# A change to a kernel

A Trainium2 kernel in raw Bass. Each change is traced through the code before it is run; then its result is given, and at the end why.

## The inputs

The reference program's inputs, by name, type and shape:

~~~text
x: float32 [32, 64, 288]
cond_1152: float32 [32, 288]
L0_cond_P: float32 [288, 64]
L0_cond_W: float32 [2016, 288]
L0_cond_b: float32 [2016]
L1_cond_W_qkv: float32 [288, 864]
L1_cond_b_qkv: float32 [864]
L1_cond_W_proj: float32 [288, 288]
L1_cond_b_proj: float32 [288]
L1_cond_W_fc1: float32 [288, 1152]
L1_cond_b_fc1: float32 [1152]
L1_cond_W_fc2: float32 [1152, 288]
L1_cond_b_fc2: float32 [288]
L1_cond_W_ada: float32 [288, 1728]
L1_cond_b_ada: float32 [1728]
~~~

## The kernel

This version passes the check below. Parts that the changes do not touch are left out, as marked.

~~~python
from contextlib import ExitStack
from math import factorial
import numpy as np
import concourse.bass as bass
from concourse import mybir
ALU = mybir.AluOpType
ACT = mybir.ActivationFunctionType
AX = mybir.AxisListType
F32 = mybir.dt.float32
B, L, C = 32, 64, 288
H, DH = 16, 18
D = 64
FF = 4 * C
KC, NK = 96, C // 96
NP = B // 2
G = 2
NG = NP // G
GT = G * 128
# ... lines 19 to 21 left out
SQUARINGS = 5
TERMS = 5
# ... lines 24 to 26 left out
C_ID = 0
C_ID2 = 128
C_M1 = C_ID2 + 64
C_M2 = C_M1 + 32
C_NGT = C_M2 + 32
C_LE = C_NGT + 64
C_LV = C_LE + 64
C_UP = C_LV + 6 * 64
# ... lines 35 to 42 stand in the diff
    c[i, C_ID + i] = 1
    c[i, C_ID2 + i % 64] = 1
    r, q = np.arange(32)[:, None], np.arange(32)[None, :]
    for p in range(4):
        top = p % 2 == 0
        c[32 * p:32 * p + 32, C_M1:C_M1 + 32] = (q > r) if top else -1.0 * (q < r)
        c[32 * p:32 * p + 32, C_M2:C_M2 + 32] = -1.0 * (q < r) if top else (q > r)
    i, j = np.arange(64)[:, None], np.arange(64)[None, :]
    c[:64, C_NGT:C_NGT + 64] = -1.0 * (i > j)
    c[:64, C_LE:C_LE + 64] = i <= j
    for level in range(6):
        s = 1 << level
        c[:64, C_LV + 64 * level:C_LV + 64 * level + 64] = ((i // s) % 2 == 0) & (j // s == i // s + 1)
    c[:64, C_UP:C_UP + 64] = j > i
# ... lines 57 to 63 stand in the diff
    with ExitStack() as ctx:
        def sb(name, shape):
            return ctx.enter_context(nc.sbuf_tensor(name, shape, F32))
        def sem(name):
            return ctx.enter_context(nc.semaphore(name))
        ps = ctx.enter_context(nc.psum_tensor("ps", [128, 8, 512], F32))
        cst = sb("cst", [128, NCONST])
# ... lines 71 to 75 left out
        wf1 = sb("wf1", [KC, NK, FF])
        wf2 = sb("wf2", [128, NF, C])
        bqs, bks = sb("bqs", [128, 4]), sb("bks", [128, 4])
        bvs, bps, bf2s = sb("bvs", [128, C]), sb("bps", [128, C]), sb("bf2s", [128, C])
        bf1s = sb("bf1s", [128, NF])
# ... lines 81 to 87 stand in the diff
        eT = sb("eT", [KC, NK, B])
        areaA = sb("areaA", [128, NK * NP * 128 + 768])
        xTs = areaA[0:KC, 0:NK * 2048].rearrange("p (k t) -> p k t", k=NK)
        hx = areaA[:, 0:NF * GT].rearrange("p (n t) -> p n t", n=NF)
        hg = areaA[:, NF * GT:2 * NF * GT].rearrange("p (n t) -> p n t", n=NF)
        hs = areaA[:, 2 * NF * GT:3 * NF * GT].rearrange("p (n t) -> p n t", n=NF)
        areaB = sb("areaB", [128, NK * 6 * C])
        wada = areaB[0:KC, :].rearrange("p (k n) -> p k n", k=NK)
        Pm = areaB[:, 0:2048].rearrange("p (r q m) -> p r q m", r=4, q=4)
        Pt = areaB[:, 2048:4096].rearrange("p (r q m) -> p r q m", r=4, q=4)
# ... lines 98 to 104 stand in the diff
        areaD = sb("areaD", [128, 2048])
        Fm = areaD[:, 0:1024].rearrange("p (n j) -> p n j", n=NP)
        Am = areaD[:, 1024:2048].rearrange("p (n j) -> p n j", n=NP)
        Vb = areaD[:, 0:G * 8 * 4 * VW].rearrange("p (g n b v) -> p g n b v", g=G, n=8, b=2)
        oN = areaD[:, 1216 + 0:1216 + G * 2 * 8 * DH].rearrange("p (g b n d) -> p g b n d", g=G, b=2, n=8)
        areaE = sb("areaE", [128, 2048])
        zT = areaE[:, 0:1024].rearrange("p (n t) -> p n t", n=NP)
        wT = areaE[:, 1024:2048].rearrange("p (n t) -> p n t", n=NP)
# ... lines 113 to 131 stand in the diff
        Z, Zt = sb("Z", [D, D]), sb("Zt", [D, D])
        Ztl = sb("Ztl", [D, 6, D])
        X, Xt = sb("X", [D, D]), sb("Xt", [D, D])
        P1, P2 = sb("P1", [D, D]), sb("P2", [D, D])
        tV = sb("tV", [D, D])
        Fq = sb("Fq", [D, 2, D])
        Us = sb("Us", [KC, NK, D])
        Ut = sb("Ut", [128, C])
        hT = sb("hT", [KC, NK, GT])
        xn = sb("xn", [128, G, C])
        st = sb("st", [128, G, 6])
        mv = sb("mv", [128, G, 2])
        ve = sb("ve", [128, G])
        held = sb("held", [1, 1])
# ... lines 146 to 152 stand in the diff
        ld_w, ld_m, ld_f = sem("ld_w"), sem("ld_m"), sem("ld_f")
        s_silu, s_exp = sem("s_silu"), sem("s_exp")
# ... lines 155 to 164 stand in the diff
        a_Q, a_q, a_K, a_k, a_V, a_v = (sem(n) for n in ("a_Q", "a_q", "a_K", "a_k", "a_V", "a_v"))
        a_S, a_mx, a_sub, a_exp, a_PT, a_pt = (sem(n) for n in ("a_S", "a_mx", "a_sub", "a_exp", "a_PT", "a_pt"))
        a_PV, a_rd, a_o, a_OT, a_ot, a_Y, a_y, a_res = (sem(n) for n in (
            "a_PV", "a_rd", "a_o", "a_OT", "a_ot", "a_Y", "a_y", "a_res"))
        s_vz = sem("s_vz")
        m_st, m_rs, m_xn, m_T, m_mod, m_hT = (sem(n) for n in ("m_st", "m_rs", "m_xn", "m_T", "m_mod", "m_hT"))
        m_F, m_sq, m_hx, m_in, m_th, m_g = (sem(n) for n in ("m_F", "m_sq", "m_hx", "m_in", "m_th", "m_g"))
        m_Y, m_y, m_res, m_out = (sem(n) for n in ("m_Y", "m_y", "m_res", "m_out"))
        out_t = out.rearrange("(n t) c -> t n c", t=128)
# ... lines 174 to 182 stand in the diff
            sp.dma_start(wada, Wada).then_inc(ld_ada, 16)
            sp.dma_start(bac[:], bada_col).then_inc(ld_ada, 16)
# ... lines 185 to 191 stand in the diff
            for b in range(2):
                for half in range(2):
                    at = 64 * b + 32 * half
                    sp.dma_start(Fm[at:at + 32], rows[b]).then_inc(ld_f, 16)
            with sp.Fori(0, NG) as u:
                sp.wait_ge(m_res, 2 * u + 2)
                sp.dma_start(out_t[:, bass.ds(G * u, G)], xs[:, bass.ds(G * u, G)]).then_inc(m_out, 16)
            sp.wait_ge(m_out, 16 * NG)
        @block.gpsimd
        def _(pool):
            for t, src in ((wq, Wq), (wk, Wk), (wv, Wv), (wp, Wp), (bqs, bq), (bks, bk), (bvs, bv), (bps, bp)):
# ... lines 203 to 213 stand in the diff
            def shift(mod, done, n, which, g):
                pool.wait_ge(mod, n)
                pool.tensor_tensor(hT[:].rearrange("p k (b t) -> p k b t", b=4),
                                   hT[:].rearrange("p k (b t) -> p k b t", b=4),
                                   adaT[:, which, :, bass.ds(4 * g, 4)].unsqueeze(3).broadcast_to([KC, NK, 4, L]),
                                   ALU.add).then_inc(done, 1)
            def residual(yready, done, n, g, gate):
                pool.wait_ge(yready, n)
                pool.tensor_tensor(tp[:], tp[:], gate[:, bass.ds(G * g, G)], ALU.mult).then_inc(done, 1)
                pool.wait_ge(done, 2 * n - 1)
                pool.tensor_tensor(xs[:, bass.ds(G * g, G)], xs[:, bass.ds(G * g, G)], tp[:], ALU.add).then_inc(done, 1)
# ... lines 225 to 250 left out
            with pool.Fori(1, NG - 1) as u:
                mstep(u, True, True)
            mstep(NG - 1, True, False)
            residual(m_y, m_res, NG, NG - 1, gate_m)
        @block.scalar
# ... lines 256 to 267 stand in the diff
                    nc.scalar.activation(kT[:, c], ps[:, 6 + c // 2, 256 * (c % 2):256 * (c % 2) + 256],
                                         ACT.Identity, bias=bks[:, c:c + 1]).then_inc(a_k, 1)
            def ot_out(n):
                act.wait_ge(a_OT, n)
                for g in range(G):
                    for q in range(2):
                        src = ps[0:72, 6 + g, :].rearrange("p (b q h t) -> p q h b t", b=2, q=2, h=2)[:, q]
                        nc.scalar.activation(oT[:, g, q].rearrange("p h (b t) -> p h b t", b=2), src,
                                             ACT.Copy).then_inc(a_ot, 1)
# ... lines 277 to 280 left out
            def pt_out(n):
                for r in range(4):
                    act.wait_ge(a_PT, 4 * n - 3 + r)
                    nc.scalar.activation(Pt[:, r].rearrange("p q m -> p (q m)"), ps[:, r, :], ACT.Copy).then_inc(a_pt, 1)
# ... lines 285 to 299 left out
            def mstep(u):
# ... lines 301 to 307 left out
                nc.scalar.activation(hs, hs, ACT.Tanh, scale=GELU_C).then_inc(m_th, 1)
# ... lines 309 to 311 left out
        def _(dve):
            v = nc.vector
            count = [0]
            def link(ins):
# ... lines 316 to 373 stand in the diff
            v.tensor_copy(Vn[:], ps[0:KC, 0, 0:NK * D].rearrange("p (k d) -> p k d", k=NK)).then_inc(s_dv, 1)
            link(v.tensor_scalar(tV[:], AT[:, 0:D], tauc[:, 0:1], None, ALU.mult))
            dve.wait_ge(s_pe, 2)
            link(v.tensor_scalar(Z[:], ps[0:D, 1, 0:D], tauc[:, 0:1], None, ALU.mult))
            link(v.tensor_tensor(Z[:], Z[:], cst[0:D, C_UP:C_UP + D], ALU.mult))
            v.tensor_tensor(Zl[:], Z[:].unsqueeze(1).broadcast_to([D, 6, D]),
                            cst[0:D, C_LV:C_LV + 384].rearrange("p (l j) -> p l j", l=6), ALU.mult).then_inc(s_dv, 1)
            dve.wait_ge(s_pe, 3)
            v.tensor_copy(Ztl[:], ps[0:D, 2, 0:384].rearrange("p (l j) -> p l j", l=6)).then_inc(s_dv, 1)
            v.tensor_tensor(X[:], i64, Zl[:, 0], ALU.subtract).then_inc(s_dv, 1)
            dve.wait_ge(s_dv, 3)
            v.tensor_tensor(Xt[:], i64, Ztl[:, 0], ALU.subtract).then_inc(s_dv, 1)
            for level in range(1, 6):
                dve.wait_ge(s_pe, 3 + 2 * level - 1)
                v.tensor_copy(P1[:], ps[0:D, 0, 0:D]).then_inc(s_dv, 1)
                v.tensor_copy(P2[:], ps[0:D, 0, D:2 * D]).then_inc(s_dv, 1)
                dve.wait_ge(s_pe, 3 + 2 * level)
                v.tensor_tensor(X[:], X[:], ps[0:D, 1, 0:D], ALU.subtract).then_inc(s_dv, 1)
                v.tensor_tensor(Xt[:], Xt[:], ps[0:D, 1, D:2 * D], ALU.subtract).then_inc(s_dv, 1)
            dve.wait_ge(s_pe, 14)
            v.tensor_copy(Fq[:, 0], ps[0:D, 2, 0:D]).then_inc(s_dv, 1)
            v.tensor_copy(Fq[:, 1], ps[0:D, 2, 0:D]).then_inc(s_dv, 1)
            dve.wait_ge(s_pe, 15)
            v.tensor_tensor(Us[:, 0], cst[0:KC, C_ID:C_ID + D], ps[0:KC, 3, 0:D], ALU.subtract).then_inc(s_dv, 1)
            v.tensor_scalar(Us[:, 1:3], ps[0:KC, 3, D:3 * D].rearrange("p (k d) -> p k d", k=2), -1.0, None,
                            ALU.mult).then_inc(s_dv, 1)
# ... lines 400 to 473 stand in the diff
            for h in range(2):
                dve.wait_ge(s_w, h + 1)
                v.tensor_scalar(wT[:, 8 * h:8 * h + 8], ps[:, 6 + h, :].rearrange("p (n t) -> p n t", n=8),
                                0.5, None, ALU.mult).then_inc(s_ws, 1)
            dve.wait_ge(ld_x, 16)
            for n in range(NP):
                dve.wait_ge(s_xr, n + 1)
                v.tensor_tensor(xs[:, n], xs[:, n], ps[:, n % 4, 0:C], ALU.add).then_inc(s_xrs, 1)
            v.memset(areaD[:, 0:G * 8 * 4 * VW], 0.0).then_inc(s_vz, 1)
# ... lines 483 to 487 left out
            dve.wait_ge(s_xrs, NP)
            def stats(stat, rstd, xnd, n, g):
                for t in range(G):
                    v.bn_stats(st[:, t], xs[:, bass.ds(G * g + t, 1)].rearrange("p a c -> p (a c)")).then_inc(stat[1], 1)
# ... lines 492 to 496 left out
                v.tensor_scalar(ve[:], mv[:, :, 1], LN_EPS, None, ALU.add).then_inc(stat[0], 1)
                dve.wait_ge(rstd, n)
                for t in range(G):
                    v.tensor_scalar(xn[:, t], xs[:, bass.ds(G * g + t, 1)].rearrange("p a c -> p (a c)"),
                                    mv[:, t, 0:1], rs[:, t:t + 1], ALU.subtract, ALU.mult).then_inc(xnd, 1)
            def scale(T, mod, n, which, g):
                dve.wait_ge(T, n)
                src = ps[0:KC, 4:6, :].rearrange("p b n -> p (b n)")[:, 0:NK * GT].rearrange(
                    "p (k b t) -> p k b t", k=NK, b=4)
                v.tensor_tensor(hT[:].rearrange("p k (b t) -> p k b t", b=4), src,
                                adaT[:, which, :, bass.ds(4 * g, 4)].unsqueeze(3).broadcast_to([KC, NK, 4, L]),
                                ALU.mult).then_inc(mod, 1)
            def q_out(n):
                dve.wait_ge(a_Q, n)
                for c in range(4):
                    v.tensor_scalar(qT[:, c], ps[:, 4 + c // 2, 256 * (c % 2):256 * (c % 2) + 256], bqs[:, c:c + 1],
                                    float(DH) ** -0.5, ALU.add, ALU.mult).then_inc(a_q, 1)
            def v_out(n):
                dve.wait_ge(a_V, n)
                for g in range(G):
                    for b in range(2):
                        at = slice(64 * b, 64 * b + 64)
                        v.tensor_tensor(
                            Vb[at, g, :, b].rearrange("p n (h v) -> p n h v", v=VW)[:, :, :, 0:DH],
                            ps[at, 6 + g, 0:C].rearrange("p (n h d) -> p n h d", n=8, h=2),
                            bvs[at, :].rearrange("p (n h d) -> p n h d", n=8, h=2), ALU.add).then_inc(a_v, 1)
            def maxima(n):
# ... lines 524 to 527 left out
                for r in range(4):
                    v.tensor_tensor(Pm[:, r].rearrange("p q (b m) -> p (q b) m", m=L), ps[:, r, :].rearrange("p (q m) -> p q m", m=L),
                                    mx[:, 8 * r:8 * r + 8].unsqueeze(2).broadcast_to([128, 8, L]),
                                    ALU.subtract).then_inc(a_sub, 1)
            def norm(n):
                for g in range(G):
                    dve.wait_ge(a_PV, 2 * n - 1 + g)
                    for h in range(2):
                        at = slice(64 * h, 64 * h + 64)
                        src = ps[at, 4 + 2 * g:6 + 2 * g, 0:304].rearrange("p q (r b v) -> p q r b v", r=4, b=2)
                        v.reciprocal(rden[at, 2 * g:2 * g + 2], src[:, :, :, :, h * VW + DH]).then_inc(a_rd, 1)
                    dve.wait_ge(a_rd, 4 * n - 2 + 2 * g)
                    for h in range(2):
                        at = slice(64 * h, 64 * h + 64)
                        for q in range(2):
                            src = ps[at, 4 + 2 * g + q, 0:304].rearrange("p (r b v) -> p r b v", r=4, b=2)
# ... lines 544 to 548 left out
            def proj_out(Y, y, res, n, bank, bias, half):
                dve.wait_ge(res, 2 * n - 2)
                for t in range(G):
                    dve.wait_ge(Y, G * n - 1 + t)
                if half is None:
                    v.tensor_tensor(tp[:], ps[:, bank:bank + 2, 0:C], bias[:].unsqueeze(1).broadcast_to([128, G, C]),
                                    ALU.add).then_inc(y, 1)
                else:
                    v.scalar_tensor_tensor(out=tp[:], in0=ps[:, bank:bank + 2, 0:C], scalar=half,
                                           in1=bias[:].unsqueeze(1).broadcast_to([128, G, C]),
                                           op0=ALU.mult, op1=ALU.add).then_inc(y, 1)
            A_ST = (a_st, dch2 := sem("a_bn"))
# ... lines 561 to 587 left out
            M_ST = (m_st, sem("m_bn"))
            stats(M_ST, m_rs, m_xn, 1, 0)
            scale(m_T, m_mod, 1, 3, 0)
            def mstep(u, prev, nxt):
# ... lines 592 to 597 left out
                v.tensor_scalar(hs[:], hs[:], GELU_A, 1.0, ALU.mult, ALU.add).then_inc(m_in, 1)
                dve.wait_ge(m_in, 2 * u + 1)
                dve.wait_ge(m_hx, 9 * u + 9)
                v.tensor_tensor(hs[:], hs[:], hx[:], ALU.mult).then_inc(m_in, 1)
# ... lines 602 to 606 left out
                v.scalar_tensor_tensor(out=hg[:], in0=hs[:], scalar=1.0, in1=hx[:], op0=ALU.add,
                                       op1=ALU.mult).then_inc(m_g, 1)
# ... lines 609 to 611 left out
            with dve.Fori(1, NG - 1) as u:
                mstep(u, True, True)
            mstep(NG - 1, True, False)
            proj_out(m_Y, m_y, m_res, NG, 6, bf2s, 0.5)
        @block.tensor
# ... lines 617 to 628 stand in the diff
                    for k in range(NK):
                        col = part * C + c * KC
                        ins = mm(ps[0:KC, 4, 32 * (NK * a + c):32 * (NK * a + c) + 32], wada[:, k, col:col + KC],
                                 sT[:, k], k == 0, k == NK - 1)
# ... lines 633 to 658 stand in the diff
            pe.wait_ge(s_dv, 1)
            for k in range(NK):
                ins = mm(ps[0:D, 1, 0:D], Vn[:, k], Vn[:, k], k == 0, k == NK - 1)
            ins.then_inc(s_pe, 1)
            pe.wait_ge(s_dv, 2)
            for level in range(6):
                ins = nc.tensor.transpose(ps[0:D, 2, D * level:D * level + D], Zl[:, level], i64)
            ins.then_inc(s_pe, 1)
            for level in range(1, 6):
                pe.wait_ge(s_dv, 5 + 4 * (level - 1))
                mm(ps[0:D, 0, 0:D], Ztl[:, level], X[:])
                mm(ps[0:D, 0, D:2 * D], Zl[:, level], Xt[:]).then_inc(s_pe, 1)
                pe.wait_ge(s_dv, 5 + 4 * (level - 1) + 2)
                mm(ps[0:D, 1, 0:D], Xt[:], P1[:])
                mm(ps[0:D, 1, D:2 * D], X[:], P2[:]).then_inc(s_pe, 1)
            pe.wait_ge(s_dv, 25)
            mm(ps[0:D, 2, 0:D], Xt[:], tV[:]).then_inc(s_pe, 1)
# ... lines 676 to 709 stand in the diff
                    for k in range(NK):
# ... lines 711 to 717 stand in the diff
                    for b in range(2):
                        at = slice(64 * b, 64 * b + 64)
                        ins = mm(ps[at, 6 + h, L * (n % 8):L * (n % 8) + L], Bm[at, n], zT[at, n])
                ins.then_inc(s_w, 1)
            for n in range(NP):
# ... lines 723 to 725 left out
                for b in range(2):
                    at = slice(64 * b, 64 * b + 64)
                    ins = mm(ps[at, n % 4, 0:C], wT[at, n], Ut[at])
                ins.then_inc(s_xr, 1)
            def turn(xnd, T, n):
                pe.wait_ge(xnd, G * n)
# ... lines 732 to 748 left out
            def scores(n):
                pe.wait_ge(a_q, 4 * n)
                pe.wait_ge(a_k, 4 * n)
                for t in range(G):
                    for q in range(2):
                        for b in range(2):
                            tok = slice(128 * t + 64 * b, 128 * t + 64 * b + 64)
                            at = 256 * t + 128 * q + 64 * b
# ... lines 757 to 865 left out
def kernel(x, cond_1152, L0_cond_P, L0_cond_W, L0_cond_b, L1_cond_W_qkv, L1_cond_b_qkv, L1_cond_W_proj,
# ... lines 867 to 871 left out
    def rep(a, n):
        return np.tile(np.asarray(a)[None], (n,) + (1,) * np.asarray(a).ndim)
# ... lines 874 to 883 left out
    fold_b = np.zeros((32, D), np.float32)
    for r in range(32):
        for c in range(D):
            if c != r:
                k = packed[r, c] if c > r else packed[32 + c, 32 + r]
                fold_w[r, c], fold_b[r, c] = Wr[k], br[k]
    Wqkv, bqkv = np.asarray(L1_cond_W_qkv), np.asarray(L1_cond_b_qkv)
    bada = np.asarray(L1_cond_b_ada).reshape(6, C)
    arrays = {
        "x": tokens,
        "xT": chunks(tokens.T),
# ... lines 895 to 904 stand in the diff
        "bk": heads(bqkv[None, C:2 * C]).reshape(4, 128).T,
        "Wv": chunks(Wqkv[:, 2 * C:]),
        "bv": rep(bqkv[2 * C:], 128),
        "Wp": np.asarray(L1_cond_W_proj).reshape(2, 4, 2, DH, C).transpose(1, 3, 0, 2, 4).reshape(72, 4, C),
        "bp": rep(L1_cond_b_proj, 128),
        "Wf1": chunks(np.asarray(L1_cond_W_fc1)),
# ... lines 911 to 926 left out
~~~

## The check

Each version is built for the chip and then run in the instruction-level simulator with its race detector on. The run must end, and the outputs must be finite and agree with the reference within bounds. A version can fail by a data race, a semaphore race, a deadlock, NaN or inf, wrong values, a read of memory that it has not written, or a refusal by the build. The simulator fills memory that was never written with NaN and refuses most reads of bytes that still belong to an earlier tile.

## Change 1, to the kernel above

~~~diff
--- before.py
+++ after.py
@@ -35,8 +35,17 @@
 C_EYE = C_UP + 64
 C_TINY = C_EYE + C
 C_HALF = C_TINY + 1
-C_ONE = C_HALF + 2
-NCONST = C_ONE + 1
+C_4I = C_HALF + 2
+C_2I = C_4I + 128
+C_N2I = C_2I + 128
+C_ONES = C_N2I + 128
+NCONST = C_ONES + B
+E_STAGES = 1 + (TERMS - 1) + 1 + SQUARINGS
+E_FIRST = 20
+QR_STEPS = 1 + 32 * 13 + 32 * 12 - 1
+FOLD_AT = 11
+def E_ACT(stage, q):
+    return 3 * (q + 1) if stage == 0 else 12 + 4 * (stage - 1) + q + 1
 def constants():
     c = np.zeros((128, NCONST), np.float32)
     i = np.arange(128)
@@ -57,7 +66,9 @@
     c[:64, C_EYE:C_EYE + C] = np.eye(64, C)
     c[:, C_TINY] = 1e-30
     c[:, C_HALF:C_HALF + 2] = -0.5
-    c[:, C_ONE] = 1
+    for at, value in ((C_4I, 4), (C_2I, 2), (C_N2I, -2)):
+        c[np.arange(128), at + np.arange(128)] = value
+    c[:, C_ONES:] = 1
     return c
 def cond_block_kernel(nc, x, xT, condT, PT_, Wfold, bfold, Wada, bada_col, bada_gate, Wq, Wk, bq, bk,
                       Wv, bv, Wp, bp, Wf1, bf1, Wf2, bf2, consts, scratch, out):
@@ -81,7 +92,7 @@
         gate_a = sb("gate_a", [128, NP, C])
         adaT = sb("adaT", [KC, 4, NK, B])
         bac = sb("bac", [KC, 4, NK])
-        bag = sb("bag", [B, 2, C])
+        bag = sb("bag", [1, 2, C])
         gates = sb("gates", [B, 2, C])
         cT = sb("cT", [KC, NK, B])
         sT = sb("sT", [KC, NK, B])
@@ -98,7 +109,7 @@
         oT = areaB[0:72, 4096:5120].rearrange("p (g q h t) -> p g q h t", g=G, q=2, h=2)
         areaC = sb("areaC", [128, NK * 2048 + 2048])
         wfold = areaC[0:KC, 0:NK * 2048].rearrange("p (k n) -> p k n", k=NK)
-        bfs = areaC[0:B, NK * 2048:NK * 2048 + 2048]
+        bfs = areaC[0:1, NK * 2048:NK * 2048 + 2048]
         gate_m = areaC[:, 0:NP * C].rearrange("p (n c) -> p n c", n=NP)
         XY = areaC[:, NP * C:NP * C + 2048].rearrange("p (n s j) -> p n s j", n=NP, s=2)
         Bm = areaC[:, NP * C + 2048:NP * C + 3072].rearrange("p (n j) -> p n j", n=NP)
@@ -113,19 +124,16 @@
         qT = areaE[:, 0:1024].rearrange("p (c t) -> p c t", c=4)
         kT = areaE[:, 1024:2048].rearrange("p (c t) -> p c t", c=4)
         vB = areaD[0:B, :]
-        sel = areaE[0:B, :]
         Ft = areaE[:, 0:1024].rearrange("p (n j) -> p n j", n=NP)
         cI = areaE[:, 1024:1664].rearrange("p (k s j) -> p k s j", k=TERMS, s=2)
         Zl = areaE[0:D, 1664:2048].rearrange("p (l j) -> p l j", l=6)
-        AT_ = sb("AT_", [128, C])
-        AT = AT_[0:D, :]
-        scr = sb("scr", [D, C])
-        selj = sb("selj", [128, D])
+        AT = sb("AT", [D, C])
+        tp = sb("tp", [128, G, C])
+        bc = tp[0:D, 0]
+        scr = tp[0:D, 1]
         TAU = sb("TAU", [D, D])
-        q_G_, q_al, q_m = sb("q_G_", [128, 1]), sb("q_al", [D, 1]), sb("q_m", [D, 1])
-        q_sq, q_sg, q_nb = sb("q_sq", [D, 1]), sb("q_sg", [D, 1]), sb("q_nb", [D, 1])
-        q_w, q_den, q_rd = sb("q_w", [D, 1]), sb("q_den", [D, 1]), sb("q_rd", [D, 1])
-        q_G = q_G_[0:D, :]
+        q_G, q_m, q_sg, q_se = (sb(n, [D, 1]) for n in ("q_G", "q_m", "q_sg", "q_se"))
+        q_sq, q_nb, q_w, q_den = (sb(n, [D, 1]) for n in ("q_sq", "q_nb", "q_w", "q_den"))
         q_t1, q_cf = sb("q_t1", [D, 1]), sb("q_cf", [D, 1])
         tauc = sb("tauc", [D, 1])
         Vn = sb("Vn", [KC, NK, D])
@@ -146,7 +154,6 @@
         rs = sb("rs", [128, G])
         mx = sb("mx", [128, 32])
         rden = sb("rden", [128, 4, 4, 2])
-        tp = sb("tp", [128, G, C])
         ident = cst[:, C_ID:C_ID + 128]
         i64 = cst[0:D, C_ID:C_ID + D]
         ld_c, ld_v, ld_ada, ld_q, ld_x, ld_xt = (sem(n) for n in ("ld_c", "ld_v", "ld_ada", "ld_q", "ld_x", "ld_xt"))
@@ -155,10 +162,10 @@
         s_vps, s_vsb, s_bounce = sem("s_vps"), sem("s_vsb"), sem("s_bounce")
         s_ada, s_adas, s_gps, s_gsb = sem("s_ada"), sem("s_adas"), sem("s_gps"), sem("s_gsb")
         s_gbc, s_gbs = sem("s_gbc"), sem("s_gbs")
-        s_zero = sem("s_zero")
-        s_sel, s_bc, q_dve, s_sig, q_act = (sem(n) for n in ("s_sel", "s_bc", "q_dve", "s_sig", "q_act"))
+        q_ch, q_sig, q_act = sem("q_ch"), sem("q_sig"), sem("q_act")
+        s_b1, s_ft, s_mk, s_ci, e_h, e_sum = (sem(n) for n in ("s_b1", "s_ft", "s_mk", "s_ci", "e_h", "e_sum"))
         s_pe, s_dv = sem("s_pe"), sem("s_dv")
-        s_am, e_pe, e_dv = sem("s_am"), sem("e_pe"), sem("e_dv")
+        s_am, e_pe, e_act = sem("s_am"), sem("e_pe"), sem("e_act")
         s_z, s_zs, s_w, s_ws, s_xr, s_xrs = (sem(n) for n in ("s_z", "s_zs", "s_w", "s_ws", "s_xr", "s_xrs"))
         dch = sem("dch")
         a_st, a_rs, a_xn, a_T, a_mod, a_hT = (sem(n) for n in ("a_st", "a_rs", "a_xn", "a_T", "a_mod", "a_hT"))
@@ -174,9 +181,9 @@
         block = ctx.enter_context(nc.Block())
         @block.sync
         def _(sp):
+            sp.dma_start(AT[:], PT_).then_inc(ld_q, 16)
+            sp.dma_start(cst[:], consts).then_inc(ld_q, 16)
             sp.dma_start(cT[:], condT).then_inc(ld_c, 16)
-            sp.dma_start(AT, PT_).then_inc(ld_q, 16)
-            sp.dma_start(cst[:], consts).then_inc(ld_q, 16)
             for h in range(2):
                 sp.dma_start(wfold[:, :, 1024 * h:1024 * h + 1024], Wfold[:, :, 1024 * h:1024 * h + 1024]).then_inc(ld_v, 16)
             sp.dma_start(bfs, bfold).then_inc(ld_v, 16)
@@ -185,7 +192,7 @@
             sp.dma_start(bag[:], bada_gate).then_inc(ld_ada, 16)
             sp.dma_start(xTs, xT).then_inc(ld_xt, 16)
             sp.dma_start(xs[:], x.rearrange("(n t) c -> t n c", t=128)).then_inc(ld_x, 16)
-            sp.wait_ge(s_vsb, 1)
+            sp.wait_ge(s_vsb, 4)
             sp.dma_start(scratch, vB).then_inc(s_bounce, 16)
             sp.wait_ge(s_bounce, 16)
             rows = scratch.rearrange("(n b) (r j) -> b r n j", b=2, j=D)
@@ -203,11 +210,41 @@
                 pool.dma_start(t[:], src).then_inc(ld_w, 16)
             for t, src in ((wf1, Wf1), (wf2, Wf2), (bf1s, bf1), (bf2s, bf2)):
                 pool.dma_start(t[:], src).then_inc(ld_m, 16)
+            pool.wait_ge(ld_ada, 48)
+            for a in (1, 3):
+                pool.tensor_scalar(bac[:, a], bac[:, a], 1.0, None, ALU.add).then_inc(s_b1, 1)
             pool.wait_ge(ld_q, 32)
-            with pool.Fori(0, D) as j:
-                pool.wait_ge(s_bc, j)
-                pool.wait_ge(s_sig, j)
-                pool.tensor_copy(selj[0:D], cst[0:D, bass.ds(C_ID + j, 1)].to_broadcast([D, D])).then_inc(s_sel, 1)
+            pool.wait_ge(ld_f, 64)
+            m1 = cst[:, C_M1:C_M1 + 32].unsqueeze(1).broadcast_to([128, NP, 32])
+            m2 = cst[:, C_M2:C_M2 + 32].unsqueeze(1).broadcast_to([128, NP, 32])
+            t1, t2 = XY[:, :, 0, 0:32], XY[:, :, 1, 0:32]
+            pool.tensor_tensor(t1, Fm[:, :, 0:32], m1, ALU.mult).then_inc(s_mk, 1)
+            pool.wait_ge(s_ft, 1)
+            pool.tensor_tensor(t2, Ft[:, :, 0:32], m2, ALU.mult).then_inc(s_mk, 1)
+            pool.wait_ge(s_mk, 2)
+            for b in range(2):
+                top, low = slice(64 * b, 64 * b + 32), slice(64 * b + 32, 64 * b + 64)
+                pool.tensor_tensor(Am[top, :, 0:32], t1[top], t2[top], ALU.add).then_inc(s_am, 1)
+                pool.wait_ge(s_am, 4 * b + 1)
+                pool.tensor_copy(Am[top, :, 32:64], Fm[top, :, 32:64]).then_inc(s_am, 1)
+                pool.wait_ge(s_am, 4 * b + 2)
+                pool.tensor_scalar(Am[low, :, 0:32], Ft[low, :, 32:64], -1.0, None, ALU.mult).then_inc(s_am, 1)
+                pool.wait_ge(s_am, 4 * b + 3)
+                pool.tensor_tensor(Am[low, :, 32:64], t1[low], t2[low], ALU.add).then_inc(s_am, 1)
+                pool.wait_ge(s_am, 4 * b + 4)
+            for k in range(TERMS):
+                for s in range(2):
+                    coef = float((-1) ** k / factorial(2 * k + s))
+                    pool.tensor_scalar(cI[:, k, s], cst[:, C_ID2:C_ID2 + D], coef, None, ALU.mult).then_inc(s_ci, 1)
+            pool.wait_ge(s_ci, 2 * TERMS)
+            for q in range(4):
+                pool.wait_ge(e_act, 3 * q + 3)
+                pool.tensor_tensor(XY[:, 4 * q:4 * q + 4], XY[:, 4 * q:4 * q + 4],
+                                   cI[:, TERMS - 1].unsqueeze(1).broadcast_to([128, 4, 2, D]), ALU.add).then_inc(e_h, 1)
+            for q in range(4):
+                pool.wait_ge(e_act, E_ACT(E_STAGES - 1, q))
+                pool.tensor_tensor(Bm[:, 4 * q:4 * q + 4], XY[:, 4 * q:4 * q + 4, 0], XY[:, 4 * q:4 * q + 4, 1],
+                                   ALU.add).then_inc(e_sum, 1)
             def rstd(stat, done, n):
                 pool.wait_ge(stat, n)
                 pool.tensor_tensor(rs[:], ve[:], cst[:, C_HALF:C_HALF + G], ALU.pow).then_inc(done, 1)
@@ -256,12 +293,59 @@
         def _(act):
             act.wait_ge(ld_c, 16)
             nc.scalar.activation(eT[:], cT[:], ACT.Exp, scale=-1.0).then_inc(s_exp, 1)
+            def skew_out(n):
+                act.wait_ge(s_vps, n + 1)
+                nc.scalar.activation(vB[:, 512 * n:512 * n + 512], ps[0:B, n, :], ACT.Copy,
+                                     scale=1.0 / (1 << SQUARINGS)).then_inc(s_vsb, 1)
+            def ada_out(a):
+                if a == 0:
+                    act.wait_ge(s_ada, 1)
+                    act.wait_ge(s_b1, 2)
+                for k in range(NK):
+                    at = 32 * (NK * a + k)
+                    nc.scalar.activation(adaT[:, a, k], ps[0:KC, 4, at:at + 32], ACT.Identity,
+                                         bias=bac[:, a, k:k + 1]).then_inc(s_adas, 1)
+            def gates_out():
+                act.wait_ge(s_gps, 1)
+                nc.scalar.activation(gates[:], ps[0:B, 5:7, 0:C], ACT.Copy).then_inc(s_gsb, 1)
+            def gate_out(n):
+                act.wait_ge(s_gbc, n + 1)
+                nc.scalar.activation((gate_a if n < NP else gate_m)[:, n % NP], ps[:, 4 + n % 4, 0:C],
+                                     ACT.Copy).then_inc(s_gbs, 1)
+            def exp_out(stage, q):
+                act.wait_ge(e_pe, 4 * stage + q + 1)
+                src = ps[:, q, :].rearrange("p (n s j) -> p n s j", n=4, s=2)
+                quarter = slice(4 * q, 4 * q + 4)
+                if stage == 0:
+                    src = ps[:, q, 0:4 * D].rearrange("p (n j) -> p n j", n=4)
+                    nc.scalar.activation(Bm[:, quarter], src, ACT.Copy).then_inc(e_act, 1)
+                    for s in range(2):
+                        coef = float((-1) ** TERMS / factorial(2 * TERMS + s))
+                        nc.scalar.activation(XY[:, quarter, s], src, ACT.Copy, scale=coef).then_inc(e_act, 1)
+                elif stage == TERMS - 1:
+                    nc.scalar.activation(XY[:, quarter], src, ACT.Copy, scale=2.0).then_inc(e_act, 1)
+                elif stage == TERMS:
+                    src = ps[:, q, 0:4 * D].rearrange("p (n j) -> p n j", n=4)
+                    nc.scalar.activation(XY[:, quarter, 1], src, ACT.Copy, scale=-1.0).then_inc(e_act, 1)
+                else:
+                    nc.scalar.activation(XY[:, quarter], src, ACT.Copy).then_inc(e_act, 1)
             act.wait_ge(ld_q, 32)
-            with act.Fori(0, D) as j:
-                act.wait_ge(s_sig, j + 1)
-                act.wait_ge(q_dve, 13 * j)
-                nc.scalar.activation(q_sq[:], ps[0:D, 7, 0:1], ACT.Sqrt, scale=4.0).then_inc(q_act, 1)
-                nc.scalar.activation(q_sg[:], ps[0:D, 7, 0:1], ACT.Identity, bias=cst[0:D, C_TINY:C_TINY + 1]).then_inc(q_act, 1)
+            for j in range(D):
+                act.wait_ge(q_sig, j + 1)
+                rows = slice(0, D) if j < 32 else slice(32, D)
+                nc.scalar.activation(q_sq[rows], q_sg[rows], ACT.Sqrt, scale=4.0).then_inc(q_act, 1)
+                if 3 <= j < 7:
+                    skew_out(j - 3)
+                if 7 <= j < 9:
+                    ada_out(2 * (j - 7))
+                    ada_out(2 * (j - 7) + 1)
+                if j == 8:
+                    gates_out()
+                for n in range(3 * (j - 9), min(3 * (j - 8), 2 * NP)):
+                    if n >= 0:
+                        gate_out(n)
+                if j >= E_FIRST and j < E_FIRST + 4 * E_STAGES:
+                    exp_out((j - E_FIRST) // 4, (j - E_FIRST) % 4)
             def k_out(n):
                 act.wait_ge(a_K, n)
                 for c in range(4):
@@ -316,58 +400,57 @@
                 count[0] += 1
                 ins.then_inc(dch, 1)
                 dve.wait_ge(dch, count[0])
-            for t in (AT_, selj, q_G_):
-                v.memset(t[D:128, :], 0.0).then_inc(s_zero, 1)
             dve.wait_ge(s_exp, 1)
             link(v.tensor_scalar(eT[:], eT[:], 1.0, None, ALU.add))
             link(v.reciprocal(eT[:], eT[:]))
             v.tensor_tensor(sT[:], eT[:], cT[:], ALU.mult).then_inc(s_silu, 1)
-            dve.wait_ge(s_vps, 1)
-            dve.wait_ge(ld_v, 48)
-            v.tensor_tensor(vB, ps[0:B, 0:4, :].rearrange("p b n -> p (b n)"), bfs, ALU.add).then_inc(s_vsb, 1)
-            dve.wait_ge(s_ada, 1)
-            dve.wait_ge(ld_ada, 48)
-            link(v.tensor_tensor(adaT[:], ps[0:KC, 4, 0:384].rearrange("p (a k b) -> p a k b", a=4, k=NK),
-                                 bac[:].unsqueeze(3).broadcast_to([KC, 4, NK, B]), ALU.add))
-            v.tensor_scalar(adaT[:, 1], adaT[:, 1], 1.0, None, ALU.add).then_inc(s_adas, 1)
-            v.tensor_scalar(adaT[:, 3], adaT[:, 3], 1.0, None, ALU.add).then_inc(s_adas, 1)
+            steps = [0]
+            def qr(ins):
+                steps[0] += 1
+                ins.then_inc(q_ch, 1)
+                return steps[0]
+            v.memset(TAU[:], 0.0).then_inc(q_ch, 1)
+            steps[0] = 1
             dve.wait_ge(ld_q, 32)
-            v.tensor_copy(sel.rearrange("p (b t) -> p b t", t=L),
-                          cst[0:B, C_ID:C_ID + B].unsqueeze(2).broadcast_to([B, B, L])).then_inc(s_gsb, 1)
-            dve.wait_ge(s_gps, 1)
-            v.tensor_tensor(gates[:], ps[0:B, 5:7, 0:C], bag[:], ALU.add).then_inc(s_gsb, 1)
-            for n in range(2 * NP):
-                dve.wait_ge(s_gbc, n + 1)
-                v.tensor_copy((gate_a if n < NP else gate_m)[:, n % NP], ps[:, n % 4, 0:C]).then_inc(s_gbs, 1)
-            dve.wait_ge(ld_q, 32)
-            with dve.Fori(0, D) as j:
-                bc = ps[0:D, 6, 0:C]
-                bj = ps[0:D, 6, bass.ds(j, 1)]
-                aj = AT[:, bass.ds(j, 1)]
-                dve.wait_ge(s_bc, j + 1)
-                v.tensor_tensor_reduce(out=scr[:], in0=AT, in1=bc, scale=1.0, scalar=0.0, op0=ALU.mult,
-                                       op1=ALU.add, accum_out=q_G).then_inc(q_dve, 1)
-                v.tensor_scalar(q_al[:], bj, 1.0, None, ALU.mult).then_inc(q_dve, 1)
-                v.tensor_scalar(q_m[:], bj, 0.0, -0.5, ALU.is_ge, ALU.add).then_inc(q_dve, 1)
-                dve.wait_ge(q_dve, 13 * j + 3)
-                v.tensor_scalar(bj, bj, 0.0, None, ALU.mult).then_inc(q_dve, 1)
-                dve.wait_ge(q_act, 2 * j + 1)
-                v.tensor_scalar(q_nb[:], q_m[:], q_sq[:, 0:1], None, ALU.mult).then_inc(q_dve, 1)
-                dve.wait_ge(q_dve, 13 * j + 5)
-                v.tensor_scalar(q_w[:], aj, q_nb[:, 0:1], q_G[:, 0:1], ALU.mult, ALU.add).then_inc(q_dve, 1)
-                dve.wait_ge(q_act, 2 * j + 2)
-                v.tensor_scalar(q_den[:], q_al[:], q_nb[:, 0:1], q_sg[:, 0:1], ALU.mult, ALU.add).then_inc(q_dve, 1)
-                dve.wait_ge(q_dve, 13 * j + 7)
-                v.reciprocal(q_rd[:], q_den[:]).then_inc(q_dve, 1)
-                v.tensor_scalar(q_t1[:], cst[0:D, bass.ds(C_ID + j, 1)], q_nb[:, 0:1], None, ALU.mult).then_inc(q_dve, 1)
-                dve.wait_ge(q_dve, 13 * j + 9)
-                v.tensor_scalar(aj, aj, cst[0:D, bass.ds(C_LE + j, 1)], q_t1[:, 0:1], ALU.mult, ALU.add).then_inc(q_dve, 1)
-                v.tensor_scalar(q_cf[:], q_w[:], q_rd[:, 0:1], cst[0:D, bass.ds(C_NGT + j, 1)], ALU.mult, ALU.mult).then_inc(q_dve, 1)
-                dve.wait_ge(q_dve, 13 * j + 11)
-                v.scalar_tensor_tensor(out=AT, in0=bc, scalar=q_cf[:, 0:1], in1=AT, op0=ALU.mult,
-                                       op1=ALU.add).then_inc(q_dve, 1)
-                v.tensor_scalar(TAU[:, bass.ds(j, 1)], q_rd[:], 1.0, None, ALU.mult).then_inc(q_dve, 1)
-            dve.wait_ge(q_dve, 13 * D)
+            updated = 1
+            for j in range(D):
+                rows = slice(0, D) if j < 32 else slice(32, D)
+                a, tail = AT[rows], bc[rows]
+                dve.wait_ge(q_ch, updated)
+                for at in ((0, 32) if j < 32 else (32,)):
+                    src = slice(32 * (j // 32), 32 * (j // 32) + 32)
+                    n = qr(v.stream_shuffle(bc[at:at + 32, j:C], AT[src, j:C], [j % 32] * 32))
+                dve.wait_ge(q_ch, n)
+                qr_sq = v.tensor_tensor_reduce(out=scr[rows, j:C], in0=tail[:, j:C], in1=tail[:, j:C], scale=1.0, scalar=0.0,
+                                               op0=ALU.mult, op1=ALU.add, accum_out=q_sg[rows])
+                qr_sq.then_inc(q_sig, 1)
+                dve.wait_ge(q_sig, j + 1)
+                dots = qr(v.tensor_tensor_reduce(out=scr[rows, j:C], in0=a[:, j:C], in1=tail[:, j:C], scale=1.0, scalar=0.0,
+                                                 op0=ALU.mult, op1=ALU.add, accum_out=q_G[rows]))
+                qr(v.tensor_scalar(q_se[rows], q_sg[rows], 1e-30, None, ALU.max))
+                half = qr(v.tensor_scalar(q_m[rows], tail[:, j:j + 1], 0.0, -0.5, ALU.is_ge, ALU.add))
+                dve.wait_ge(q_ch, half)
+                dve.wait_ge(q_act, j + 1)
+                n = qr(v.tensor_scalar(q_nb[rows], q_m[rows], q_sq[rows, 0:1], None, ALU.mult))
+                dve.wait_ge(q_ch, n)
+                n = qr(v.tensor_scalar(q_den[rows], tail[:, j:j + 1], q_nb[rows, 0:1], q_se[rows, 0:1], ALU.mult, ALU.add))
+                w = qr(v.tensor_scalar(q_w[rows], a[:, j:j + 1], q_nb[rows, 0:1], q_G[rows, 0:1], ALU.mult, ALU.add))
+                dve.wait_ge(q_ch, n)
+                n = qr(v.reciprocal(TAU[rows, j:j + 1], q_den[rows]))
+                t1 = qr(v.tensor_scalar(q_t1[rows], cst[rows, C_ID + j:C_ID + j + 1], q_nb[rows, 0:1], None, ALU.mult))
+                dve.wait_ge(q_ch, n)
+                n = qr(v.tensor_scalar(q_cf[rows], q_w[rows], TAU[rows, j:j + 1], cst[rows, C_NGT + j:C_NGT + j + 1],
+                                       ALU.mult, ALU.mult))
+                dve.wait_ge(q_ch, n)
+                if j < D - 1:
+                    updated = qr(v.scalar_tensor_tensor(out=a[:, j + 1:C], in0=tail[:, j + 1:C], scalar=q_cf[rows, 0:1],
+                                                        in1=a[:, j + 1:C], op0=ALU.mult, op1=ALU.add))
+                qr(v.tensor_scalar(a[:, j:j + 1], a[:, j:j + 1], cst[rows, C_LE + j:C_LE + j + 1], q_t1[rows, 0:1],
+                                   ALU.mult, ALU.add))
+                if j == FOLD_AT:
+                    dve.wait_ge(ld_f, 64)
+                    v.transpose(Ft.rearrange("p n j -> p (n j)"), Fm.rearrange("p n j -> p (n j)")).then_inc(s_ft, 1)
+            dve.wait_ge(q_ch, steps[0])
             link(v.tensor_tensor_reduce(out=scr[:, 0:D], in0=TAU[:], in1=i64, scale=1.0, scalar=0.0, op0=ALU.mult,
                                         op1=ALU.add, accum_out=tauc[:]))
             dve.wait_ge(s_pe, 1)
@@ -400,74 +483,6 @@
             v.tensor_scalar(Ut[:], ps[:, 4, 0:C], -1.0, None, ALU.mult).then_inc(s_dv, 1)
             dve.wait_ge(s_dv, 30)
             v.tensor_tensor(Ut[:, 0:D], Ut[:, 0:D], cst[:, C_ID2:C_ID2 + D], ALU.add).then_inc(s_dv, 1)
-            for k in range(TERMS):
-                for s in range(2):
-                    coef = float((-1) ** k / factorial(2 * k + s))
-                    v.tensor_scalar(cI[:, k, s], cst[:, C_ID2:C_ID2 + D], coef, None, ALU.mult).then_inc(e_dv, 1)
-            dve.wait_ge(ld_f, 64)
-            scaled = 1.0 / (1 << SQUARINGS)
-            link(v.tensor_scalar(Fm[:], Fm[:], scaled, None, ALU.mult))
-            link(v.transpose(Ft.rearrange("p n j -> p (n j)"), Fm.rearrange("p n j -> p (n j)")))
-            m1 = cst[:, C_M1:C_M1 + 32].unsqueeze(1).broadcast_to([128, NP, 32])
-            m2 = cst[:, C_M2:C_M2 + 32].unsqueeze(1).broadcast_to([128, NP, 32])
-            link(v.tensor_tensor(XY[:, :, 0, 0:32], Fm[:, :, 0:32], m1, ALU.mult))
-            link(v.tensor_tensor(XY[:, :, 1, 0:32], Ft[:, :, 0:32], m2, ALU.mult))
-            link(v.tensor_tensor(XY[:, :, 0, 32:64], XY[:, :, 0, 0:32], XY[:, :, 1, 0:32], ALU.add))
-            for b in range(2):
-                top, low = slice(64 * b, 64 * b + 32), slice(64 * b + 32, 64 * b + 64)
-                v.tensor_copy(Am[top, :, 0:32], XY[top, :, 0, 32:64]).then_inc(s_am, 1)
-                v.tensor_copy(Am[top, :, 32:64], Fm[top, :, 32:64]).then_inc(s_am, 1)
-                v.tensor_scalar(Am[low, :, 0:32], Ft[low, :, 32:64], -1.0, None, ALU.mult).then_inc(s_am, 1)
-                v.tensor_copy(Am[low, :, 32:64], XY[low, :, 0, 32:64]).then_inc(s_am, 1)
-            dve.wait_ge(s_am, 8)
-            base = 2 * TERMS
-            hv = lambda t, h: t[:, 8 * h:8 * h + 8]
-            pb = lambda h: ps[:, 2 * h:2 * h + 2, :].rearrange("p b n -> p (b n)")
-            for h in range(2):
-                dve.wait_ge(e_pe, h + 1)
-                v.tensor_copy(hv(Bm, h), pb(h)[:, 0:512].rearrange("p (n j) -> p n j", n=8)).then_inc(e_dv, 1)
-                dve.wait_ge(e_dv, base + 4 * h + 1)
-                for s in range(2):
-                    k = TERMS
-                    coef = float((-1) ** k / factorial(2 * k + s))
-                    v.tensor_scalar(hv(XY, h)[:, :, s], hv(Bm, h), coef, None, ALU.mult).then_inc(e_dv, 1)
-                dve.wait_ge(e_dv, base + 4 * h + 3)
-                v.tensor_tensor(hv(XY, h), hv(XY, h), cI[:, TERMS - 1].unsqueeze(1).broadcast_to([128, 8, 2, D]),
-                                ALU.add).then_inc(e_dv, 1)
-            base += 8
-            n_pe = 2
-            for k in range(TERMS - 2, 0, -1):
-                for h in range(2):
-                    n_pe += 1
-                    dve.wait_ge(e_pe, n_pe)
-                    v.tensor_tensor(hv(XY, h), pb(h).rearrange("p (n s j) -> p n s j", n=8, s=2),
-                                    cI[:, k].unsqueeze(1).broadcast_to([128, 8, 2, D]), ALU.add).then_inc(e_dv, 1)
-            base += 2 * (TERMS - 2)
-            for h in range(2):
-                n_pe += 1
-                dve.wait_ge(e_pe, n_pe)
-                v.tensor_scalar(hv(XY, h), pb(h).rearrange("p (n s j) -> p n s j", n=8, s=2), 2.0, None,
-                                ALU.mult).then_inc(e_dv, 1)
-            base += 2
-            for h in range(2):
-                n_pe += 1
-                dve.wait_ge(e_pe, n_pe)
-                v.scalar_tensor_tensor(out=hv(XY, h)[:, :, 1], in0=hv(Am, h), scalar=2.0,
-                                       in1=pb(h)[:, 0:512].rearrange("p (n j) -> p n j", n=8),
-                                       op0=ALU.mult, op1=ALU.subtract).then_inc(e_dv, 1)
-            base += 2
-            for k in range(SQUARINGS):
-                for h in range(2):
-                    n_pe += 1
-                    dve.wait_ge(e_pe, n_pe)
-                    p4 = pb(h).rearrange("p (n s j) -> p n s j", n=8, s=2)
-                    for s in range(2):
-                        v.scalar_tensor_tensor(out=hv(XY, h)[:, :, s], in0=hv(XY, h)[:, :, s],
-                                               scalar=4.0 if s == 0 else 2.0, in1=p4[:, :, s],
-                                               op0=ALU.mult, op1=ALU.add).then_inc(e_dv, 1)
-            base += 4 * SQUARINGS
-            dve.wait_ge(e_dv, base)
-            v.tensor_tensor(Bm[:], XY[:, :, 0], XY[:, :, 1], ALU.add).then_inc(e_dv, 1)
             for h in range(2):
                 dve.wait_ge(s_z, h + 1)
                 v.tensor_copy(zT[:, 8 * h:8 * h + 8], ps[:, 4 + h, :].rearrange("p (n t) -> p n t", n=8)).then_inc(s_zs, 1)
@@ -617,12 +632,14 @@
         def _(pe):
             def mm(out_, lhsT, rhs, first=True, last=True):
                 return nc.tensor.matmul(out_, lhsT, rhs, start=first, stop=last)
+            ones = cst[0:1, C_ONES:C_ONES + B]
+            pe.wait_ge(ld_q, 32)
             pe.wait_ge(s_silu, 1)
             pe.wait_ge(ld_v, 48)
             for n in range(4):
                 for k in range(NK):
-                    ins = mm(ps[0:B, n, :], sT[:, k], wfold[:, k, 512 * n:512 * n + 512], k == 0, k == NK - 1)
-            ins.then_inc(s_vps, 1)
+                    mm(ps[0:B, n, :], sT[:, k], wfold[:, k, 512 * n:512 * n + 512], k == 0, False)
+                mm(ps[0:B, n, :], ones, bfs[:, 512 * n:512 * n + 512], False, True).then_inc(s_vps, 1)
             pe.wait_ge(ld_ada, 48)
             for a, part in enumerate((0, 1, 3, 4)):
                 for c in range(NK):
@@ -633,26 +650,57 @@
             ins.then_inc(s_ada, 1)
             for n, part in enumerate((2, 5)):
                 for k in range(NK):
-                    ins = mm(ps[0:B, 5 + n, 0:C], sT[:, k], wada[:, k, part * C:part * C + C], k == 0, k == NK - 1)
+                    mm(ps[0:B, 5 + n, 0:C], sT[:, k], wada[:, k, part * C:part * C + C], k == 0, False)
+                ins = mm(ps[0:B, 5 + n, 0:C], ones, bag[:, n], False, True)
             ins.then_inc(s_gps, 1)
-            pe.wait_ge(s_gsb, 2)
-            pe.wait_ge(s_vsb, 1)
-            pe.wait_ge(ld_q, 32)
+            pe.wait_ge(s_gsb, 1)
+            pe.wait_ge(s_adas, 4 * NK)
             for n in range(2 * NP):
                 if n >= 4:
                     pe.wait_ge(s_gbs, n - 3)
                 p = n % NP
-                mm(ps[:, n % 4, 0:C], sel[:, 128 * p:128 * p + 128], gates[:, n // NP]).then_inc(s_gbc, 1)
-            pe.wait_ge(s_zero, 3)
-            with pe.Fori(0, D) as j:
-                pe.wait_ge(s_sel, j + 1)
-                pe.wait_ge(q_dve, 13 * j)
-                mm(ps[0:D, 6, 0:C], selj[:], AT_[:]).then_inc(s_bc, 1)
-                pe.wait_ge(q_dve, 13 * j + 1)
-                pe.wait_ge(q_act, 2 * j)
-                mm(ps[0:D, 7, 0:1], selj[:], q_G_[:]).then_inc(s_sig, 1)
-            pe.wait_ge(q_dve, 13 * D)
+                for b in range(2):
+                    one = cst[0:B, C_ID + 2 * p + b:C_ID + 2 * p + b + 1].broadcast_to([B, L])
+                    ins = mm(ps[64 * b:64 * b + 64, 4 + n % 4, 0:C], one, gates[:, n // NP])
+                ins.then_inc(s_gbc, 1)
+            def product(left, right, width, q, added):
+                for lhs, rhs, out_ in added:
+                    nc.tensor.matmul(out_, lhs, rhs, start=rhs is added[0][1], stop=False, skip_group_check=True)
+                for n in range(4):
+                    for b in range(2):
+                        at = slice(64 * b, 64 * b + 64)
+                        ins = nc.tensor.matmul(ps[at, q, width * n:width * n + width], left[at, 4 * q + n],
+                                               right[at, 4 * q + n], start=not added and n == 0, stop=True,
+                                               skip_group_check=True)
+                ins.then_inc(e_pe, 1)
+            pe.wait_ge(s_am, 8)
+            pe.wait_ge(s_vsb, 4)
+            for stage in range(E_STAGES):
+                for q in range(4):
+                    bank = ps[:, q, :].rearrange("p (n s j) -> p n s j", n=4, s=2)
+                    mine = slice(4 * q, 4 * q + 4)
+                    if stage == 0:
+                        product(Am, Am, D, q, [])
+                        continue
+                    if stage == 1:
+                        pe.wait_ge(e_h, q + 1)
+                    else:
+                        pe.wait_ge(e_act, E_ACT(stage - 1, q))
+                    if stage < TERMS:
+                        k = TERMS - 1 - stage
+                        added = [] if k == 0 else [
+                            (ident, cI[:, k].unsqueeze(1).broadcast_to([128, 4, 2, D]), bank)]
+                        product(Bm, XY, 2 * D, q, added)
+                    elif stage == TERMS:
+                        product(Am, XY[:, :, 1], D, q,
+                                [(cst[:, C_N2I:C_N2I + 128], Am[:, mine], ps[:, q, 0:4 * D].rearrange("p (n j) -> p n j", n=4))])
+                    else:
+                        product(XY[:, :, 0], XY, 2 * D, q,
+                                [(cst[:, C_4I:C_4I + 128], XY[:, mine, 0], bank[:, :, 0]),
+                                 (cst[:, C_2I:C_2I + 128], XY[:, mine, 1], bank[:, :, 1])])
+            pe.wait_ge(q_ch, QR_STEPS)
             pe.wait_ge(s_gbs, 2 * NP)
+            pe.wait_ge(e_act, E_ACT(E_STAGES - 1, 3))
             for k in range(NK):
                 ins = nc.tensor.transpose(ps[0:KC, 0, D * k:D * k + D], AT[:, KC * k:KC * k + KC], i64)
             ins.then_inc(s_pe, 1)
@@ -676,34 +724,8 @@
             pe.wait_ge(s_dv, 27)
             for k in range(NK):
                 mm(ps[0:KC, 3, D * k:D * k + D], AT[:, KC * k:KC * k + KC], Fq[:, 0])
-            mm(ps[:, 4, 0:C], Fq[:].rearrange("p a b -> p (a b)"), AT).then_inc(s_pe, 1)
-            def products(left, right, width, h):
-                for n in range(8):
-                    for b in range(2):
-                        at = slice(64 * b, 64 * b + 64)
-                        o = ps[at, 2 * h + n * width // 512, n * width % 512:n * width % 512 + width]
-                        ins = mm(o, left[at, 8 * h + n], right[at, 8 * h + n])
-                ins.then_inc(e_pe, 1)
-            done = 2 * TERMS
-            pe.wait_ge(s_am, 8)
+            mm(ps[:, 4, 0:C], Fq[:].rearrange("p a b -> p (a b)"), AT[:]).then_inc(s_pe, 1)
             pe.wait_ge(s_dv, 31)
-            for h in range(2):
-                products(Am, Am, D, h)
-            for k in range(TERMS - 2, -1, -1):
-                for h in range(2):
-                    pe.wait_ge(e_dv, done + (4 * h + 4 if k == TERMS - 2 else h + 1))
-                    products(Bm, XY, 2 * D, h)
-                done += 8 if k == TERMS - 2 else 2
-            for h in range(2):
-                pe.wait_ge(e_dv, done + h + 1)
-                products(Am, XY[:, :, 1], D, h)
-            done += 2
-            for k in range(SQUARINGS):
-                for h in range(2):
-                    pe.wait_ge(e_dv, done + (h + 1 if k == 0 else 2 * h + 2))
-                    products(XY[:, :, 0], XY, 2 * D, h)
-                done += 2 if k == 0 else 4
-            done += 4
             pe.wait_ge(ld_xt, 16)
             for h in range(2):
                 for b in range(2):
@@ -711,7 +733,7 @@
                         rhs = xTs[:, k].rearrange("p (n b t) -> p b n t", b=2, t=L)[:, b, 8 * h:8 * h + 8]
                         ins = mm(ps[64 * b:64 * b + 64, 4 + h, :], Us[:, k], rhs, k == 0, k == NK - 1)
                 ins.then_inc(s_z, 1)
-            pe.wait_ge(e_dv, done + 1)
+            pe.wait_ge(e_sum, 4)
             for h in range(2):
                 pe.wait_ge(s_zs, h + 1)
                 for n in range(8 * h, 8 * h + 8):
@@ -895,10 +917,10 @@
         "condT": chunks(np.asarray(cond_1152).T),
         "PT": np.asarray(L0_cond_P).T,
         "Wfold": chunks(fold_w.reshape(2048, C).T),
-        "bfold": rep(fold_b.reshape(2048), B),
+        "bfold": fold_b.reshape(1, 2048),
         "Wada": chunks(np.asarray(L1_cond_W_ada)),
         "bada_col": bada[[0, 1, 3, 4]].reshape(4, NK, KC).transpose(2, 0, 1),
-        "bada_gate": rep(bada[[2, 5]], B),
+        "bada_gate": bada[[2, 5]][None],
         "Wq": chunks(heads(Wqkv[:, 0:C])),
         "Wk": chunks(heads(Wqkv[:, C:2 * C])),
         "bq": heads(bqkv[None, 0:C]).reshape(4, 128).T,
~~~

### Trace

1. Hunks in order.
- Constants: `C_ONE` becomes `C_4I`, `C_2I`, `C_N2I`, `C_ONES`; stage counts and `E_ACT` are added.
- `bag` and `bfs` shrink to one partition. `sel`, `selj`, `AT_` go; `bc` and `scr` become views of `tp`.
- Semaphores: `q_dve`, `e_dv`, `s_zero`, `s_sel`, `s_bc`, `s_sig` out; `q_ch`, `q_sig`, `e_act`, `e_h`, `e_sum`, `s_b1`, `s_ft`, `s_mk`, `s_ci` in.
- Sync: DMA order, and `s_vsb` 4.
- Pool: `bac` plus one, mask work into `Am`, `cI`, two steps of the exponential.
- Scalar: PSUM evacuation of banks 0 to 7 between square roots.
- Vector: the QR unrolled with `stream_shuffle`; the exponential removed.
- Tensor: bias matmuls, gates in banks 4 to 7, exponential in banks 0 to 3 before the QR ends.
- Host: unreplicated biases.

2. QR counts. For j below 32: two shuffles, dots, `q_se`, `q_m`, `q_nb`, `q_den`, `q_w`, reciprocal, `q_t1`, `q_cf`, update, column write: 13. From 32 on there is one shuffle: 12. At j = 63 the update is skipped. With the memset: 1 + 416 + 384 - 1 = 800 = `QR_STEPS`, which `pe.wait_ge(q_ch, QR_STEPS)` needs.

3. QR hazards on the Vector queue. The Trainium skill's VectorE page says the drain does not make a same-engine read after write safe. At j = 0, `wait_ge(q_ch, 1)` covers the TAU memset; two shuffles end at 3 and are awaited; `q_sig` orders `q_sg`; `half` is 6, awaited, and covers dots (4) and `q_se` (5). `q_nb` is 7, awaited. `q_den` 8 is awaited; `q_w` is 9, reciprocal 10 is awaited, which covers 9. `q_t1` 11, `q_cf` 12, awaited, which covers 11. Update 13, column write 14. At j = 1 the wait is for 13 only. Does unfinished 14 conflict with the shuffle? It touches column 0 and `q_t1`; the shuffle reads `AT[src, 1:C]`. Disjoint, and `q_t1` is rewritten only after later waits.

4. Quadrants. At j = 40, `rows` is 32:64 for `a`, `tail`, `cst`, the scalars and outputs, so two-input instructions start in one quadrant. At j below 32 all start at 0. The one shuffle that crosses has a single input and 32 partitions, 0:32 to 32:64.

5. Are the skipped elements needed? Row j of `AT` has zeros left of column j, since `cst[rows, C_LE + j]` is i <= j and earlier column writes zeroed them. So sums over `j:C` lose nothing. Rows 0:32 for j >= 32 have zero in `C_NGT` and one in `C_LE`: unchanged. `a[j,j]` becomes alpha + nb. The diagonal of `TAU` is written for each j.

6. Scalar handshake. At j Scalar waits `q_sig` j + 1, writes `q_sq`, raises `q_act`. Vector waits `q_act` j + 1 before `q_nb`, and its next `q_sg` write comes after that wait; Scalar's next `q_sq` write waits a `q_sig` issued after `q_nb` was awaited. No stale pair.

7. Deadlock by trips. j = 3 to 6: `skew_out` needs `s_vps` 1 to 4, from Tensor after `s_silu`, `ld_v`, `ld_q`; Vector gave `s_silu` before the QR. j = 7: `ada_out` needs `s_b1` 2, from Pool after `ld_ada` 48 (three transfers). j = 8: `gates_out`. j = 9 takes gates 0 to 2, and j = 19 takes 30 and 31, 32 in all; Tensor's `s_gbs` n - 3 throttles by four banks. Vector at j = 11 waits `ld_f` 64, which needs only skew 0 to 3 and the bounce. Scalar at j = 20 waits `e_pe` 1, needing `s_am` 8, needing `s_ft` from j = 11. At j = 24 it needs `e_pe` 5, from `e_h` 1, from `e_act` 3 raised at j = 20. Stages: 11 times 4 = 44, j = 20 to 63. No cycle.

8. `e_act` sums: stage 0 raises 12, ten stages raise 4 each: 52. `E_ACT(10, 3)` = 12 + 36 + 4 = 52. For q = 2 in stage 0 the value is 9. Agreement with Pool's `3 * q + 3`.

9. PSUM bits. Stage 0 uses `start=not added and n == 0`, for b = 0 on quadrants 0, 1 and b = 1 on 2, 3. By the PSUM page a first matmul clears the bank over the quadrants written, so n = 1 to 3 find clear bits and overwrite. In a squaring, the 4I matmul starts over 128 partitions, columns s = 0; the 2I matmul finds clear bits at s = 1 and overwrites; the eight products then add. `rhs is added[0][1]` is true only for the first tuple. With Horner the single identity matmul covers all 512 columns. Stage 4 has k = 0 and no addition.

10. Does omitting k = 0 lose the identity? The removed code also took `2.0` times the raw product there, keeping cosine minus identity. Stage 5 forms -2A + A^T·Y, and Scalar's `scale=-1.0` gives 2A minus the product, the removed formula. Squarings keep 4 and 2. The division by 32 moves to `skew_out`, after the bias is in the sum.

11. PSUM sharing. Banks 0 to 3: stage 0 waits `s_vsb` 4. Later stages wait the quarter's evacuation; stage 1 waits `e_h`, behind `e_act`. Banks 4 to 6: gates wait `s_adas` 12 and `s_gsb`. The QR touches no PSUM. Before `s_pe` 1 Tensor waits `s_gbs` 32 and `e_act` 52.

12. SBUF overlays. `XY`, `Bm` lie over `wfold` and `bfs`; Pool's first write waits `ld_f` 64, behind the bounce, behind `s_vsb`, behind Tensor's reads. `gate_m` writes follow the same matmuls. `Am` over `vB`: after the bounce. `t1`, `t2` in `XY` are read before `s_am` 8, and Scalar's write is later. `zT` over `Ft` and `wT` over `cI`: behind Tensor's `e_act` 52. `tp` is reused after the QR. `adaT`, now Scalar's, reaches Vector through `s_pe`.

13. Pool order: `s_mk` 2 before the sums, each `Am` step awaited, same partitions; `s_ci` 10 before `cI` is read. Pool touches no PSUM. `Bm` is rewritten after stage 10; Tensor waits `e_sum` 4.

14. New operands. `one` is a zero-step [32, 64] stationary AP; column `C_ID + 2p + b` selects that gate row. The Trainium skill does not forbid a zero step; its fast weight load range includes it, and fp32 does not use that load. `ones` [1, 32] against `bfs` [1, 512] is in bounds; `c[:, C_ONES:] = 1` fills it. Constants grow by 415 words, 1660 bytes; `scr`, `selj` give back 1408. Use of `C_ONE` in left-out lines cannot be seen.

15. Weighing. No fault was found. The riskiest accesses are the unstarted products accumulating in banks 0 to 3 (closed by the start on `added[0]` or n = 0) and the zero-step `one` as stationary operand. A pass is forecast; a build refusal over the AP or the shuffle is the residue.

Verdict before the run: it passes the check (chance of passing: 83 in 100).

### Result

The version passed the check.

## Why change 1 passed

A near version failed with a data race:

~~~text
RaceCondition: Serialization hazard (Pool instruction with Q7 core 0 reading SBUF partitions 32-47 then Pool instruction with Q7 core 2 reading SBUF partitions 32-47): the earlier instruction is Pool instruction #25 and engine Pool is only synchronized with Pool instructions through #21 when the current instruction issues; two Q7 cores both reading, or both writing, the same 16 SBUF partitions at the same time can corrupt data and hang the Pool engine (seen on trn2 hardware). Make the Pool engine wait for the earlier instruction's completion before it issues the current one.
Earlier instruction:
[cut]
~~~

From that version to this one:

~~~diff
--- before.py
+++ after.py
@@ -42,5 +42,5 @@
 NCONST = C_ONES + B
 E_STAGES = 1 + (TERMS - 1) + 1 + SQUARINGS
-E_FIRST = 18
+E_FIRST = 20
 QR_STEPS = 1 + 32 * 13 + 32 * 12 - 1
 FOLD_AT = 11
@@ -226,7 +226,11 @@
                 top, low = slice(64 * b, 64 * b + 32), slice(64 * b + 32, 64 * b + 64)
                 pool.tensor_tensor(Am[top, :, 0:32], t1[top], t2[top], ALU.add).then_inc(s_am, 1)
+                pool.wait_ge(s_am, 4 * b + 1)
                 pool.tensor_copy(Am[top, :, 32:64], Fm[top, :, 32:64]).then_inc(s_am, 1)
+                pool.wait_ge(s_am, 4 * b + 2)
                 pool.tensor_scalar(Am[low, :, 0:32], Ft[low, :, 32:64], -1.0, None, ALU.mult).then_inc(s_am, 1)
+                pool.wait_ge(s_am, 4 * b + 3)
                 pool.tensor_tensor(Am[low, :, 32:64], t1[low], t2[low], ALU.add).then_inc(s_am, 1)
+                pool.wait_ge(s_am, 4 * b + 4)
             for k in range(TERMS):
                 for s in range(2):
@@ -333,11 +337,12 @@
                 if 3 <= j < 7:
                     skew_out(j - 3)
-                if 7 <= j < 11:
-                    ada_out(j - 7)
-                if j == 9:
+                if 7 <= j < 9:
+                    ada_out(2 * (j - 7))
+                    ada_out(2 * (j - 7) + 1)
+                if j == 8:
                     gates_out()
-                if 10 <= j < 26:
-                    gate_out(2 * (j - 10))
-                    gate_out(2 * (j - 10) + 1)
+                for n in range(3 * (j - 9), min(3 * (j - 8), 2 * NP)):
+                    if n >= 0:
+                        gate_out(n)
                 if j >= E_FIRST and j < E_FIRST + 4 * E_STAGES:
                     exp_out((j - E_FIRST) // 4, (j - E_FIRST) % 4)
@@ -721,4 +726,5 @@
                 mm(ps[0:KC, 3, D * k:D * k + D], AT[:, KC * k:KC * k + KC], Fq[:, 0])
             mm(ps[:, 4, 0:C], Fq[:].rearrange("p a b -> p (a b)"), AT[:]).then_inc(s_pe, 1)
+            pe.wait_ge(s_dv, 31)
             pe.wait_ge(ld_xt, 16)
             for h in range(2):
~~~

The easiest place to break was Pool's switch between partition ranges that start at different places. Q7 cores are counted from the start partition of the operand. In `Am[low, :, 0:32]` and `Am[low, :, 32:64]` with b = 0 the operands start at 32, so core 0 reads 32-47. The next full-height instructions, the `cI` loop over `cst[:, C_ID2:C_ID2 + D]`, start at 0, so core 2 reads 32-47.

The near version had no waits between these. Its message names core 0 then core 2 on 32-47, with #25 unfinished and Pool synchronized only through #21. The pair is likely a b = 0 `low` instruction and the first `cI` `tensor_scalar`; the message as printed does not quote them. The rule comes from the message: two cores both reading, or both writing, the same 16 partitions can corrupt data and hang the engine. A shared read is enough.

This version adds `pool.wait_ge(s_am, 4 * b + 1)` to `4 * b + 4`. Before `cI` the last wait is for 8, the count of all eight `Am` instructions, so every `low` read has finished. On the way in, `pool.wait_ge(s_mk, 2)` finishes the full-height mask products. The simulator pass does not settle the chip.

The trace in hindsight. The forecast was right. Step 13 decided it with "each `Am` step awaited", the very waits that the near version lacked. It did not say why reads need ordering: the cores' map from the start partition is missing, and the crossing into the `cI` loop was not examined. The riskiest accesses it named were elsewhere. Recounted: 800 for `q_ch`, 52 for `e_act`, 32 gates and 44 stage-quarters over j = 20 to 63, 1660 bytes against 1408. The pass settles, for this checker, the doubts on the zero-step `one` operand, the shuffle and the products without a start. Use of `C_ONE` rested on left-out lines; the build passed.

To carry over. When work moves to Pool as instructions on partition slices next to full-height ones, map each operand's Q7 cores from its start partition, and check for a completion wait wherever two cores touch the same 16 partitions, reads included.
